# A change to a kernel

A Trainium2 kernel in Tile for eight cores. Each change is traced through the code before it is run; then its result is given, and at the end why.

## The inputs

From the reference program:

~~~python
kernel_name = 'mk_xattn_ffn_d1_seqx_r2_0ca223'
~~~

The reference program's inputs, by name, type and shape, before any split over the cores:

~~~text
x: bfloat16 [4, 1024, 1024]
ctx_1024: bfloat16 [4, 1024, 512]
L0_xattn_in_proj_w: bfloat16 [1024, 512]
L0_xattn_conv_w: bfloat16 [1024, 4]
L0_xattn_conv_b: bfloat16 [1024]
L0_xattn_x_proj_w: bfloat16 [64, 1024]
L0_xattn_dt_proj_w: bfloat16 [1024, 32]
L0_xattn_dt_proj_b: bfloat16 [1024]
L0_xattn_A_log: bfloat16 [1024, 16]
L0_xattn_D: bfloat16 [1024]
L0_ffn_W_base: bfloat16 [1024, 1024]
L0_ffn_b_base: bfloat16 [1024]
L0_ffn_W_router: bfloat16 [8, 1024]
L0_ffn_A_w: bfloat16 [8, 8, 1024]
L0_ffn_B_w: bfloat16 [8, 1024, 8]
~~~

## The kernel

This version passes the check below. Lines that stand in the diff are not repeated here, as marked.

~~~python
from contextlib import ExitStack
from concourse import mybir, bass
from concourse.libnrt import PhysicalAddress, get_dma_mask_from_physical, logical_to_physical_core_id
AF = mybir.ActivationFunctionType
ALU = mybir.AluOpType
# ... lines 6 to 13 stand in the diff
    b = ("core_a", "core_b")
    return {
        "x": (b, None, None),
        "ctx_1024": (b, None, None),
        "L0_xattn_in_proj_w": ("hbm", None),
        "L0_xattn_conv_w": ("hbm", None),
        "L0_xattn_conv_b": ("hbm",),
        "L0_xattn_x_proj_w": (None, "hbm"),
        "L0_xattn_dt_proj_w": ("hbm", None),
        "L0_xattn_dt_proj_b": ("hbm",),
        "L0_xattn_A_log": ("hbm", None),
        "L0_xattn_D": ("hbm",),
    }
def kernel(tc, ins, outs):
    with ExitStack() as ctx:
        _body(ctx, tc, ins, outs)
def _body(ctx, tc, ins, outs):
    nc = tc.nc
    out = outs[0]
    x = ins["x"]
    NCH = len(CHUNKS)
    TM = max(CHUNKS)
    pid = nc.sync.partition_id()
    pid2 = nc.partition_id(engines={ET.SP, ET.Pool})
    hs = nc.sync.snap(pid % 2)
    hn = nc.sync.snap(1 - hs)
    cst = ctx.enter_context(tc.sbuf_pool(name="cst", bufs=1))
    pa = ctx.enter_context(tc.sbuf_pool(name="pa", bufs=4))
    ph = ctx.enter_context(tc.sbuf_pool(name="ph", bufs=6))
    pc = ctx.enter_context(tc.sbuf_pool(name="pc", bufs=1))
    pw = ctx.enter_context(tc.sbuf_pool(name="pw", bufs=1))
    p2 = ctx.enter_context(tc.sbuf_pool(name="p2", bufs=2))
    psd = ctx.enter_context(tc.psum_pool(name="psd", bufs=2))
    psy = ctx.enter_context(tc.psum_pool(name="psy", bufs=2))
    psm = ctx.enter_context(tc.psum_pool(name="psm", bufs=2))
    def mm(out, lhsT, rhs, start, stop):
        nc.tensor.matmul(out, lhsT=lhsT, rhs=rhs, start=start, stop=stop, skip_group_check=True)
    ident = cst.tile([P, P], bf, name="ident")
    nc.gpsimd.memset(ident[:], 1.0)
    nc.gpsimd.affine_select(out=ident[:], in_=ident[:], pattern=[[1, P]], compare_op=ALU.is_equal,
                            fill=0.0, base=0, channel_multiplier=-1)
    ones = cst.tile([P, P], bf, name="ones")
    nc.vector.memset(ones[:], 1.0 / 1024.0)
    mhalf = cst.tile([P, 1], f32, name="mhalf")
    nc.vector.memset(mhalf[:], -0.5)
    ipn = ph.tile([P, 4, 512], bf, name="ipn", tag="h")
    nc.sync.dma_start(out=ipn[:], in_=ins["L0_xattn_in_proj_w"][:, :].rearrange("(j p) d -> p j d", p=P))
    ctxn = [ph.tile([P, 4, 512], bf, name=f"ctxn{g}", tag="h") for g in range(2)]
    for g in range(4):
        nc.sync.dma_start(out=ctxn[g // 2][:, (g % 2) * 2:(g % 2) * 2 + 2, :],
                          in_=ins["ctx_1024"][0, g * 256:(g + 1) * 256, :].rearrange("(j p) d -> p j d", p=P))
    cw16 = cst.tile([P, 4, 4], bf, name="cw16")
# ... lines 66 to 72 stand in the diff
    db16 = cst.tile([P, 4], bf, name="db16")
    nc.scalar.dma_start(out=db16[:], in_=ins["L0_xattn_dt_proj_b"][:].rearrange("(j p) -> p j", p=P))
    al16 = cst.tile([P, 4, 16], bf, name="al16")
# ... lines 76 to 98 stand in the diff
    for c in range(NCH):
        nb = CHUNKS[c] // 256
        for k in range(nb):
            blkof[(c, k)] = blk
            blk += 1
    def xnat_load(c, k):
        r0 = STARTS[c] + k * 128
        rows = bass.ds(hs * (CHUNKS[c] // 2) + r0, 128)
# ... lines 107 to 120 stand in the diff
    nc.vector.tensor_scalar(out=Af[:], in0=Aexp[:], scalar1=-1.0, scalar2=None, op0=ALU.mult)
    def evac(eng, out, in_):
        if eng == "A":
# ... lines 124 to 171 stand in the diff
    def z_silu(js):
        for j in js:
            nc.scalar.activation(out=sz[:, j, :], in_=sz[:, j, :], func=AF.Silu, scale=zrs[:, j:j + 1], bias=znb[:, j:j + 1])
# ... lines 175 to 294 stand in the diff
        for et in range(4):
            for n0 in range(0, 16, nn):
                PIECES.append((c, et, n0, nn))
    NP = len(PIECES)
    AT, HT, HP, PY = {}, {}, {}, {}
    def p_clear(i):
        if i >= NP:
            return
        c, et, n0, nn = PIECES[i]
        AT[i] = pa.tile([P, nn, CHUNKS[c]], f32, name="a", tag="a")
        nc.gpsimd.memset(AT[i][:, :, 0:1], 0.0)
    def p_exp(i):
        if i >= NP:
            return
# ... lines 309 to 315 stand in the diff
        c, et, n0, nn = PIECES[i]
        if c > 0 and n0 == 0:
            HP[(c, et)] = hp = p2.tile([P, 16], bf, name="hp", tag="hp")
# ... lines 319 to 325 stand in the diff
            HT[i] = ph.tile([P, nn, T], bf, name="h", tag="h")
        db = psd.tile([P, hn_, T], f32, name="db", tag="db")
# ... lines 328 to 335 stand in the diff
            out=HT[i][:, hf * hn_:(hf + 1) * hn_, :].rearrange("p n t -> p (n t)"),
            data0=AT[i][:, hf * hn_:(hf + 1) * hn_, :].rearrange("p n t -> p (n t)"),
            data1=db[:].rearrange("p n t -> p (n t)"), initial=0.0, op0=ALU.mult, op1=ALU.add)
    def p_mul(i):
        c, et, n0, nn = PIECES[i]
        T = CHUNKS[c]
        h = HT[i]
        if c < NCH - 1:
            nc.gpsimd.tensor_copy(out=S[c]["hl"][:, et, n0:n0 + nn].unsqueeze(2), in_=h[:, :, T - 1:T])
        eng = nc.vector if i in DVE_MUL else nc.gpsimd
        eng.tensor_tensor(out=h[:], in0=h[:], in1=S[c]["Cb"][:, n0:n0 + nn, :], op=ALU.mult)
    def p_sum(i):
        if not 0 <= i < NP:
            return
        c, et, n0, nn = PIECES[i]
# ... lines 351 to 357 stand in the diff
    def p_gate(i):
        if not 0 <= i < NP:
            return
        c, et, n0, nn = PIECES[i]
        T, c0 = CHUNKS[c], STARTS[c]
# ... lines 363 to 374 stand in the diff
    WS = {}
    def w_load(jp):
        half = jp // 2
        base = hs if half == 0 else hn
        r = bass.ds(base * 512 + (jp % 2) * 256, 256)
        WS[jp] = wn = ph.tile([P, 2, 1024], bf, name="wn", tag="h")
        for q, hv in ((0, hs), (1, hn)):
# ... lines 382 to 387 stand in the diff
            for k in range(4):
                for j in range(2):
                    nc.tensor.transpose(pt[:, k, j * P:(j + 1) * P], wn[:, j, (k2 * 4 + k) * P:(k2 * 4 + k + 1) * P], ident[:])
            evac("A", WT[:, k2 * 4:k2 * 4 + 4, jp * 256:(jp + 1) * 256], pt[:])
    def wr_load():
        WS["ran"] = ran = ph.tile([72, 1024], bf, name="ran", tag="h")
        for q, hv in ((0, hs), (1, hn)):
            nc.sync.dma_start(out=ran[0:8, q * 512:(q + 1) * 512], in_=ins["L0_ffn_W_router"][:, bass.ds(hv * 512, 512)])
            nc.sync.dma_start(out=ran[8:72, q * 512:(q + 1) * 512],
                              in_=ins["L0_ffn_A_w"][:, :, bass.ds(hv * 512, 512)].rearrange("e r d -> (e r) d"))
        WS["bwn"] = bwn = ph.tile([P, 8, 8, 8], bf, name="bwn", tag="h")
        for e in range(8):
            for q, hv in ((0, hs), (1, hn)):
                nc.sync.dma_start(out=bwn[:, q * 4:(q + 1) * 4, e, :],
                                  in_=ins["L0_ffn_B_w"][e, bass.ds(hv * 512, 512), :].rearrange("(j p) r -> p j r", p=P))
# ... lines 403 to 408 stand in the diff
            nc.tensor.transpose(pt[:, k, :], ran[:, k * P:(k + 1) * P], ident[0:72, 0:72])
        evac("A", WT[:, :, 1024:1096], pt[:])
        pt = psm.tile([64, 8, P], bf, name="ptb", tag="m")
        for ob in range(8):
# ... lines 413 to 418 stand in the diff
            for k in range(8):
                mm(pcs[:], ones[:], WT[:, k, g * 512:(g + 1) * 512], k == 0, k == 7)
            nc.scalar.activation(out=cs[:, g * 512:(g + 1) * 512], in_=pcs[0:1, :], func=AF.Copy, scale=1024.0)
        nc.sync.dma_start(out=Bw[65:66, :], in_=cs[:])
        pcs = psm.tile([P, 72], f32, name="pcs2", tag="m")
        for k in range(8):
# ... lines 425 to 436 stand in the diff
            for i in range(4):
# ... lines 438 to 445 stand in the diff
        for i in range(8):
            mm(pr[:, 0:73], x2[:, i, :], WT[:, i, 1024:1097], i == 0, False)
        for i in range(8):
            mm(pr[:, 73:74], sq[:, i, :], ones[:, 0:1], False, i == 7)
        ra = p2.tile([P, 74], f32, name="ra", tag="ra")
        nc.vector.tensor_copy(out=ra[:], in_=pr[:])
        nm = ra[:, 72:73]
        va = p2.tile([P, 2], f32, name="va", tag="va")
# ... lines 454 to 477 stand in the diff
        gs = p2.tile([P, 1], f32, name="gs", tag="gs")
# ... lines 479 to 494 stand in the diff
        for g in range(2):
            po = psm.tile([P, 512], f32, name="po2", tag="m")
# ... lines 497 to 562 stand in the diff
                p_exp(i + 2)
                p_carry(i + 1)
                p_scan(i, 0)
            p_sum(i - LAG)
            if i < NP:
                p_scan(i, 1)
                p_mul(i)
# ... lines 570 to 580 stand in the diff
~~~

## The check

Each version is built for the chip and then run in the instruction-level simulator with its race detector on. The run must end, and the outputs must be finite and agree with the reference within bounds. A version can fail by a data race, a semaphore race, a deadlock, NaN or inf, wrong values, a read of memory that it has not written, or a refusal by the build. The simulator fills memory that was never written with NaN and refuses most reads of bytes that still belong to an earlier tile. Tile gives a tile its slot at its first write; tiles of one tag take their slots in the order in which the code first writes them, while other ready work may be reordered; a deadlock over slots is found when the kernel is built. The race detector takes semaphore waits and drains, with what follows from them, as order. Queue order serves between TensorE's matmuls and transposes, except in the row-tile case below; on another engine it does not order a compute instruction's write after an earlier compute instruction's read, whatever the distance. It also counts as data races, when nothing orders them, two engines on one PSUM bank and 32-partition quadrant, reads included; two matmuls from different row tiles of one tiling mode into one bank and quadrant; and two Pool instructions in which different Q7 cores both read or both write the same 16 partitions, the cores being counted from each operand's start partition. A wait on an engine's compute instruction covers its earlier compute instructions. Most reads of SBUF or PSUM bytes last written under another tensor's name are refused, padding included.

## Change 1, to the kernel above

~~~diff
--- before.py
+++ after.py
@@ -6,8 +6,8 @@
 ET = mybir.EngineType
 bf = mybir.dt.bfloat16
 f32 = mybir.dt.float32
-CHUNKS = [256, 512, 256]
-STARTS = [0, 256, 768]
+CHUNKS = [512, 256, 256]
+STARTS = [0, 512, 768]
 L = 1024
 P = 128
 def input_shard_spec():
@@ -66,7 +66,7 @@
     nc.scalar.dma_start(out=cw16[:], in_=ins["L0_xattn_conv_w"][:, :].rearrange("(j p) k -> p j k", p=P))
     cb16 = cst.tile([P, 4], bf, name="cb16")
     nc.scalar.dma_start(out=cb16[:], in_=ins["L0_xattn_conv_b"][:].rearrange("(j p) -> p j", p=P))
-    xpn = cst.tile([64, 512], bf, name="xpn")
+    xpn = p2.tile([64, 512], bf, name="xpn", tag="ot")
     nc.scalar.dma_start(out=xpn[:], in_=ins["L0_xattn_x_proj_w"][:, :])
     dtn = cst.tile([P, 4, 32], bf, name="dtn")
     nc.scalar.dma_start(out=dtn[:], in_=ins["L0_xattn_dt_proj_w"][:, :].rearrange("(j p) r -> p j r", p=P))
@@ -76,23 +76,18 @@
     nc.scalar.dma_start(out=al16[:], in_=ins["L0_xattn_A_log"][:, :].rearrange("(j p) n -> p j n", p=P))
     D16 = cst.tile([P, 4], bf, name="D16")
     nc.scalar.dma_start(out=D16[:], in_=ins["L0_xattn_D"][:].rearrange("(j p) -> p j", p=P))
+    sz = cst.tile([P, 4, L], bf, name="sz")
+    for j in range(4):
+        nc.sync.dma_start(out=sz[:, j, :], in_=x[0, bass.ds(hs * 512 + j * P, P), :])
     ZR = P * 2048
-    ZMAP = [0, 1, 2, 3, 4, 5, 0, 1]
+    ZMAP = [0, 0, 0, 0, 0, 1, 2, 3]
     zer = ph.tile([P, 2048], bf, name="zer", tag="h")
     nc.gpsimd.memset(zer[:], 0.0)
-    zreg = []
-    for i in range(6):
-        zreg.append(nc.dram_tensor(f"zt{i}", [ZR + 2048], bf))
+    zreg = [nc.dram_tensor(f"zt{i}", [ZR + 2048], bf) for i in range(4)]
     zts = [zreg[k] for k in ZMAP]
-    cds = [nc.dram_tensor(f"cd{c}", [16, CHUNKS[c]], bf) for c in range(NCH)]
+    cds = nc.dram_tensor("cds", [16, L], bf)
     def zfill(i):
         nc.sync.dma_start(out=zreg[i][0:ZR].rearrange("(p f) -> p f", p=P), in_=zer[:])
-    zfill(0)
-    zfill(1)
-    sz = cst.tile([P, 4, L], bf, name="sz")
-    nc.sync.dma_start(out=sz[:], in_=x[0, bass.ds(hs * 512, 512), :].rearrange("(j p) t -> p j t", p=P))
-    for i in range(2, 6):
-        zfill(i)
     xnat = cst.tile([P, 4, 1024], bf, name="xnat")
     blk = 0
     blkof = {}
@@ -107,14 +102,10 @@
         b = blkof[(c, k)]
         nc.sync.dma_start(out=xnat[:, b, 0:512], in_=x[0, rows, bass.ds(hs * 512, 512)])
         nc.sync.dma_start(out=xnat[:, b, 512:1024], in_=x[0, rows, bass.ds(hn * 512, 512)])
-    cwf = cst.tile([P, 4, 4], f32, name="cwf")
-    nc.vector.tensor_copy(out=cwf[:], in_=cw16[:])
     cbf = cst.tile([P, 4], f32, name="cbf")
     nc.vector.tensor_copy(out=cbf[:], in_=cb16[:])
     dbf = cst.tile([P, 4], f32, name="dbf")
     nc.vector.tensor_copy(out=dbf[:], in_=db16[:])
-    Df = cst.tile([P, 4], f32, name="Df")
-    nc.vector.tensor_copy(out=Df[:], in_=D16[:])
     Aexp = cst.tile([P, 4, 16], f32, name="Aexp")
     nc.scalar.activation(out=Aexp[:], in_=al16[:], func=AF.Exp)
     Af = cst.tile([P, 4, 16], f32, name="Af")
@@ -124,48 +115,49 @@
             nc.scalar.activation(out=out, in_=in_, func=AF.Copy)
         else:
             nc.vector.tensor_copy(out=out, in_=in_)
+    cdg = cst.tile([P, 16, P], bf, name="cdg")
+    nc.gpsimd.affine_select(out=cdg[:], in_=cw16[:].rearrange("p j k -> p (j k)").unsqueeze(2).to_broadcast([P, 16, P]),
+                            pattern=[[0, 16], [1, P]], compare_op=ALU.is_equal, fill=0.0, base=0, channel_multiplier=-1)
+    Ddg = cst.tile([P, 4, P], bf, name="Ddg")
+    nc.gpsimd.affine_select(out=Ddg[:], in_=D16[:].unsqueeze(2).to_broadcast([P, 4, P]),
+                            pattern=[[0, 4], [1, P]], compare_op=ALU.is_equal, fill=0.0, base=0, channel_multiplier=-1)
     ipT = cst.tile([P, 4, 512], bf, name="ipT")
-    for dk in range(4):
-        pt = psm.tile([P, 512], bf, name="pt", tag="m")
-        for j in range(4):
-            nc.tensor.transpose(pt[:, j * P:(j + 1) * P], ipn[:, j, dk * P:(dk + 1) * P], ident[:])
-        evac("D", ipT[:, dk, :], pt[:])
-    ctxT = cst.tile([P, 4, L], bf, name="ctxT")
-    def ctx_tr(g):
+    def ip_tr():
+        pt = psd.tile([P, 4, 512], bf, name="pti", tag="db")
+        for dk in range(4):
+            for j in range(4):
+                nc.tensor.transpose(pt[:, dk, j * P:(j + 1) * P], ipn[:, j, dk * P:(dk + 1) * P], ident[:])
+            evac("A" if dk % 2 else "D", ipT[:, dk, :], pt[:, dk, :])
+    ctxT = pw.tile([P, 4, L], bf, name="ctxT", tag="wt")
+    def ctx_tr(g, e0, e1):
         for d2 in range(2):
             pt = psm.tile([P, 2, 2, P], bf, name="pt2", tag="m")
             for d in range(2):
                 dk = d2 * 2 + d
                 for j in range(2):
                     nc.tensor.transpose(pt[:, d, j, :], ctxn[g // 2][:, (g % 2) * 2 + j, dk * P:(dk + 1) * P], ident[:])
-            evac("A", ctxT[:, d2 * 2:d2 * 2 + 2, g * 256:(g + 1) * 256], pt[:].rearrange("p d j t -> p d (j t)"))
-    ctx_tr(0)
+            evac(e1 if d2 else e0, ctxT[:, d2 * 2:d2 * 2 + 2, g * 256:(g + 1) * 256], pt[:].rearrange("p d j t -> p d (j t)"))
     xpT = cst.tile([P, 4, 64], bf, name="xpT")
-    pt = psm.tile([P, 4, 64], bf, name="pt3", tag="m")
-    for j in range(4):
-        nc.tensor.transpose(pt[:, j, :], xpn[:, j * P:(j + 1) * P], ident[0:64, 0:64])
-    evac("A", xpT[:], pt[:])
     dtT = cst.tile([32, 512], bf, name="dtT")
-    pt = psm.tile([32, 512], bf, name="pt4", tag="m")
-    for j in range(4):
-        nc.tensor.transpose(pt[:, j * P:(j + 1) * P], dtn[:, j, :], ident[:])
-    evac("A", dtT[:], pt[:])
-    cdg = cst.tile([P, 4, 4, P], bf, name="cdg")
-    for j in range(4):
-        for k in range(4):
-            nc.vector.tensor_scalar(out=cdg[:, j, k, :], in0=ident[:], scalar1=cwf[:, j, k:k + 1], scalar2=None, op0=ALU.mult)
-    Ddg = cst.tile([P, 4, P], bf, name="Ddg")
-    for j in range(4):
-        nc.vector.tensor_scalar(out=Ddg[:, j, :], in0=ident[:], scalar1=Df[:, j:j + 1], scalar2=None, op0=ALU.mult)
+    def small_tr():
+        pt = psm.tile([P, 4, 64], bf, name="pt3", tag="m")
+        for j in range(4):
+            nc.tensor.transpose(pt[:, j, :], xpn[:, j * P:(j + 1) * P], ident[0:64, 0:64])
+        evac("D", xpT[:], pt[:])
+        pt = psm.tile([32, 512], bf, name="pt4", tag="m")
+        for j in range(4):
+            nc.tensor.transpose(pt[:, j * P:(j + 1) * P], dtn[:, j, :], ident[:])
+        evac("D", dtT[:], pt[:])
     zst = cst.tile([P, 4, 2, 6], f32, name="zst")
     zmv = cst.tile([P, 4, 2], f32, name="zmv")
     zrs = cst.tile([P, 4], f32, name="zrs")
     znb = cst.tile([P, 4], f32, name="znb")
-    def z_stats():
-        for j in range(4):
+    def z_stats(js):
+        for j in js:
             for k in range(2):
                 nc.vector.bn_stats(out=zst[:, j, k, :], in_=sz[:, j, k * 512:(k + 1) * 512])
             nc.vector.bn_aggr(out=zmv[:, j, :], in_=zst[:, j, :, :])
+    def z_fin():
         nc.vector.tensor_scalar(out=zrs[:], in0=zmv[:, :, 1], scalar1=1e-5, scalar2=None, op0=ALU.add)
         nc.gpsimd.tensor_tensor(out=zrs[:], in0=zrs[:], in1=mhalf[:, 0:1].to_broadcast([P, 4]), op=ALU.pow)
         nc.vector.scalar_tensor_tensor(out=znb[:], in0=zmv[:, :, 0], scalar=-1.0, in1=zrs[:], op0=ALU.mult, op1=ALU.mult)
@@ -175,120 +167,133 @@
     xdr = cst.tile([64, L], bf, name="xdr")
     ya = [cst.tile([P, 8, CHUNKS[c] // 2], bf, name=f"ya{c}") for c in range(NCH)]
     gat = nc.dram_tensor("gat", [4, L, 1024], bf)
-    WT = cst.tile([P, 8, 1097], bf, name="WT")
-    nc.gpsimd.memset(WT[:, :, 1096:1097], -1.0 / 1024.0)
+    WTH = {}
+    def wt_alloc():
+        WTH["w"] = WT = pw.tile([P, 8, 1097], bf, name="WT", tag="wt")
+        nc.gpsimd.memset(WT[:, :, 1096:1097], -1.0 / 1024.0)
     Bw = cst.tile([66, 1024], bf, name="Bw")
     CSb = cst.tile([P, 72], f32, name="CSb")
     nsend = 2 * sum(c // 256 for c in CHUNKS)
     cc = ctx.enter_context(tc.collective(
         replica_groups=[list(range(8))],
-        shared_outs=[xdr[:], gat[:, :, :]] + [t[:] for t in ya], sems=3 * NCH))
-    sem_x = cc.sems[0:NCH]
-    sem_y = cc.sems[NCH:2 * NCH]
-    sem_o = cc.sems[2 * NCH:3 * NCH]
+        shared_outs=[xdr[:], gat[:, :, :]] + [t[:] for t in ya], sems=3 + 2 * NCH + 1))
+    sem_x = cc.sems[0:3]
+    sem_y = cc.sems[3:3 + NCH]
+    sem_o = cc.sems[3 + NCH:]
     def dest(arm, peer):
         me = arm.logical % 8
         dphys = logical_to_physical_core_id(arm.logical - me + peer, arm.node_id_4 & 1, trn_type="TRN2")
         dpa = PhysicalAddress.from_phys(dphys)
         return dict(pid=dpa.pnc, routing_id=dpa.rid, dma_engine_mask=get_dma_mask_from_physical(arm.pa.phys, dphys))
     S = [dict() for _ in range(NCH)]
-    def fe_in(c, ets):
-        T, c0 = CHUNKS[c], STARTS[c]
-        s = S[c]
-        if 0 in ets:
-            s["xin"] = xin = ph.tile([P, 4, TM + 3], bf, name="xin", tag="h")
-            if c == 0:
-                nc.gpsimd.memset(xin[:, :, 0:3], 0.0)
-            else:
-                nc.gpsimd.tensor_copy(out=xin[:, :, 0:3], in_=S[c - 1]["halo"][:])
-        xin = s["xin"]
+    u = cst.tile([P, 4, L], bf, name="u")
+    dl = cst.tile([P, 4, L], bf, name="dl")
+    xT = cst.tile([P, 8, 512], bf, name="xT")
+    XI, XD, DU, DG = {}, {}, {}, {}
+    def fe_alloc(g):
+        XI[g] = xin = ph.tile([P, 4, 515], bf, name="xin", tag="h")
+        if g == 0:
+            nc.gpsimd.memset(xin[:, :, 0:3], 0.0)
+        else:
+            nc.gpsimd.tensor_copy(out=xin[:, :, 0:3], in_=halo[:])
+    halo = cst.tile([P, 4, 3], bf, name="halo")
+    def fe_in(g, o, N, ets, engs):
+        c0 = g * 512
         for et in ets:
-            pi = psm.tile([P, T], f32, name="pi", tag="m")
+            pi = psm.tile([P, N], f32, name="pi", tag="m")
             for dk in range(4):
-                mm(pi[:], ipT[:, dk, et * P:(et + 1) * P], ctxT[:, dk, c0:c0 + T], dk == 0, dk == 3)
-            evac("A", xin[:, et, 3:3 + T], pi[:])
-        if 3 in ets and c < NCH - 1:
-            s["halo"] = halo = p2.tile([P, 4, 3], bf, name="halo", tag="halo")
-            nc.gpsimd.tensor_copy(out=halo[:], in_=xin[:, :, T:T + 3])
-    def fe_conv(c, ets):
-        T, c0 = CHUNKS[c], STARTS[c]
-        s = S[c]
-        if 0 in ets:
-            s["u"] = pc.tile([P, 4, T], bf, name="u", tag=f"u{T}")
-        u, xin = s["u"], s["xin"]
+                mm(pi[:], ipT[:, dk, et * P:(et + 1) * P], ctxT[:, dk, c0 + o:c0 + o + N], dk == 0, dk == 3)
+            evac(engs[et % 2], XI[g][:, et, 3 + o:3 + o + N], pi[:])
+    def fe_halo():
+        nc.gpsimd.tensor_copy(out=halo[:], in_=XI[0][:, :, 512:515])
+    def fe_conv(g, o, N, ets):
+        c0 = g * 512 + o
         for et in ets:
-            pv = psm.tile([P, T], f32, name="pv", tag="m")
+            pv = psm.tile([P, N], f32, name="pv", tag="m")
             for k in range(4):
-                mm(pv[:], cdg[:, et, k, :], xin[:, et, k:k + T], k == 0, k == 3)
-            nc.scalar.activation(out=u[:, et, :], in_=pv[:], func=AF.Silu, bias=cbf[:, et:et + 1])
-    def fe_xd(c):
-        T, c0 = CHUNKS[c], STARTS[c]
-        u = S[c]["u"]
-        px = psm.tile([64, T], f32, name="px", tag="m")
+                mm(pv[:], cdg[:, et * 4 + k, :], XI[g][:, et, o + k:o + k + N], k == 0, k == 3)
+            nc.scalar.activation(out=u[:, et, c0:c0 + N], in_=pv[:], func=AF.Silu, bias=cbf[:, et:et + 1])
+    def fe_xd(g, o, N):
+        c0 = g * 512 + o
+        px = psm.tile([64, N], f32, name="px", tag="m")
         for et in range(4):
-            mm(px[:], xpT[:, et, :], u[:, et, :], et == 0, et == 3)
-        xd = p2.tile([64, TM], bf, name="xd", tag="xd", bufs=1)
-        evac("A", xd[:, 0:T], px[:])
-        S[c]["xd"] = xd
+            mm(px[:], xpT[:, et, :], u[:, et, c0:c0 + N], et == 0, et == 3)
+        if g not in XD:
+            XD[g] = p2.tile([64, 512], bf, name="xd", tag="xd", bufs=1)
+        evac("A", XD[g][:, o:o + N], px[:])
+    def fe_send(g, o, N, si):
+        c0 = g * 512 + o
         for arm in tc.SwitchCoreId([ET.Pool], n=256):
             me = arm.logical % 8
-            cc.remote_dma(xdr[:, c0:c0 + T], xd[:, 0:T], remote_sem=sem_x[c], **dest(arm, me ^ 1))
-    def fe_bc(c):
-        T, c0 = CHUNKS[c], STARTS[c]
-        nb = T // P
-        s = S[c]
-        xd = s["xd"]
-        cc.wait_inc(sem_x[c], 16, acquire=[xdr[:, c0:c0 + T]])
-        bc = p2.tile([64, TM], bf, name="bc", tag="bc", bufs=1)
-        nc.vector.tensor_tensor(out=bc[32:64, 0:T], in0=xd[32:64, 0:T], in1=xdr[32:64, c0:c0 + T], op=ALU.add)
-        diag = []
-        for j in range(nb):
-            zt = zts[c0 // P + j]
-            dst = zt[0:P * 2049].rearrange("(p f) -> p f", f=2049)[:, 0:2048].rearrange("p (n t) -> n p t", t=P)[:, :, 0]
-            nc.sync.dma_start(out=dst, in_=bc[32:48, j * P:(j + 1) * P])
-        for j in range(nb):
-            zt = zts[c0 // P + j]
-            dg = pc.tile([P, 2048], bf, name="dg", tag=f"dg{T}_{j}")
-            nc.sync.dma_start(out=dg[:], in_=zt[0:ZR].rearrange("(p f) -> p f", p=P))
-            diag.append(dg)
-        s["diag"] = diag
-        nc.sync.dma_start(out=cds[c][:, :], in_=bc[48:64, 0:T])
-        Cb = pc.tile([P, 16, T], bf, name="Cb", tag=f"Cb{T}")
-        nc.sync.dma_start(out=Cb[:], in_=cds[c][:, :].unsqueeze(0).to_broadcast([P, 16, T]))
-        s["Cb"] = Cb
-    def fe_dt(c):
-        T, c0 = CHUNKS[c], STARTS[c]
-        s = S[c]
-        xd, u = s["xd"], s["u"]
-        dl = pc.tile([P, 4, T], bf, name="dl", tag=f"dl{T}")
+            cc.remote_dma(xdr[:, c0:c0 + N], XD[g][:, o:o + N], remote_sem=sem_x[si], **dest(arm, me ^ 1))
+    def fe_recv(g, o, N, si):
+        c0 = g * 512 + o
+        cc.wait_inc(sem_x[si], 16, acquire=[xdr[:, c0:c0 + N]])
+    def fe_bsum(g):
+        c0 = g * 512
+        XD["bc"] = bc = p2.tile([64, 512], bf, name="bc", tag="bc", bufs=1)
+        nc.vector.tensor_tensor(out=bc[32:64, :], in0=XD[g][32:64, :], in1=xdr[32:64, c0:c0 + 512], op=ALU.add)
+    def fe_cst(g):
+        c0 = g * 512
+        nc.sync.dma_start(out=cds[:, c0:c0 + 512], in_=XD["bc"][48:64, :])
+    def fe_c(cs):
+        for c in cs:
+            T, cc0 = CHUNKS[c], STARTS[c]
+            S[c]["Cb"] = Cb = pc.tile([P, 16, T], bf, name="Cb", tag=["Cb0", "Cb1", "Cb0"][c])
+            q = 2048 // T
+            for n in range(0, 16, q):
+                nc.sync.dma_start(out=Cb[:, n:n + q, :], in_=cds[n:n + q, cc0:cc0 + T].unsqueeze(0).to_broadcast([P, q, T]))
+    def fe_bdma(js):
+        bc = XD["bc"]
+        for j in js:
+            dst = zts[j][0:P * 2049].rearrange("(p f) -> p f", f=2049)[:, 0:2048].rearrange("p (n t) -> n p t", t=P)[:, :, 0]
+            nc.sync.dma_start(out=dst, in_=bc[32:48, (j % 4) * P:(j % 4 + 1) * P])
+    def fe_bload(js):
+        for j in js:
+            DG[j] = dg = pc.tile([P, 2048], bf, name="dg", tag=f"dg{j % 6}")
+            nc.sync.dma_start(out=dg[:], in_=zts[j][0:ZR].rearrange("(p f) -> p f", p=P))
+    def fe_bsel():
+        pb = psm.tile([P, 4, 64], f32, name="pb", tag="m")
+        for j in range(4):
+            mm(pb[:, j, :], XD[0][:, j * P:(j + 1) * P], ident[0:64, 0:64], j == 0, False)
+            mm(pb[:, j, :], xdr[:, j * P:(j + 1) * P], ident[0:64, 0:64], False, True)
+        BT = p2.tile([P, 4, 16], bf, name="BT", tag="BT", bufs=1)
+        nc.vector.tensor_copy(out=BT[:], in_=pb[:, :, 32:48])
+        for j in range(4):
+            DG[j] = pc.tile([P, 2048], bf, name="dg", tag=f"dg{j}")
+        for n in range(0, 16, 8):
+            for j in range(4):
+                nc.gpsimd.affine_select(out=DG[j][:, n * P:(n + 8) * P].rearrange("p (n t) -> p n t", t=P),
+                                        in_=BT[:, j, n:n + 8].unsqueeze(2).to_broadcast([P, 8, P]),
+                                        pattern=[[0, 8], [1, P]], compare_op=ALU.is_equal, fill=0.0, base=0, channel_multiplier=-1)
+    def fe_dt(g, o, N):
+        c0 = g * 512 + o
         for et in range(4):
-            pd = psm.tile([P, T], f32, name="pd", tag="m")
-            mm(pd[:], dtT[:, et * P:(et + 1) * P], xd[0:32, 0:T], True, False)
-            mm(pd[:], dtT[:, et * P:(et + 1) * P], xdr[0:32, c0:c0 + T], False, True)
-            nc.scalar.activation(out=dl[:, et, :], in_=pd[:], func=AF.Softplus, bias=dbf[:, et:et + 1])
-        s["dl"] = dl
-        s["du"] = du = ph.tile([P, 4, TM], bf, name="du", tag="h")
+            pd = psm.tile([P, N], f32, name="pd", tag="m")
+            mm(pd[:], dtT[:, et * P:(et + 1) * P], XD[g][0:32, o:o + N], True, False)
+            mm(pd[:], dtT[:, et * P:(et + 1) * P], xdr[0:32, c0:c0 + N], False, True)
+            nc.scalar.activation(out=dl[:, et, c0:c0 + N], in_=pd[:], func=AF.Softplus, bias=dbf[:, et:et + 1])
+    def fe_du(g, o, N):
+        c0 = g * 512 + o
+        if g not in DU:
+            DU[g] = ph.tile([P, 4, 512], bf, name="du", tag="h")
         for et in range(4):
-            nc.vector.tensor_tensor(out=du[:, et, 0:T], in0=dl[:, et, :], in1=u[:, et, :], op=ALU.mult)
-    def fe_xT(c):
-        T = CHUNKS[c]
-        nb = T // P
-        s = S[c]
-        du, dl = s["du"], s["dl"]
-        s["xT"] = xT = pc.tile([P, nb, 512], bf, name="xT", tag=f"xT{T}")
-        for j0 in range(0, nb, 2):
-            pt = psm.tile([P, 2, 512], bf, name="ptx", tag="m")
-            for j in range(2):
-                for et in range(4):
-                    nc.tensor.transpose(pt[:, j, et * P:(et + 1) * P], du[:, et, (j0 + j) * P:(j0 + j + 1) * P], ident[:])
-            evac("A", xT[:, j0:j0 + 2, :], pt[:])
+            nc.vector.tensor_tensor(out=DU[g][:, et, o:o + N], in0=dl[:, et, c0:c0 + N], in1=u[:, et, c0:c0 + N], op=ALU.mult)
+    def fe_xT(g, j0, eng):
+        pt = psm.tile([P, 2, 512], bf, name="ptx", tag="m")
+        for j in range(2):
+            for et in range(4):
+                nc.tensor.transpose(pt[:, j, et * P:(et + 1) * P], DU[g][:, et, (j0 + j) * P:(j0 + j + 1) * P], ident[:])
+        evac(eng, xT[:, g * 4 + j0:g * 4 + j0 + 2, :], pt[:])
+    def fe_ac(c):
         if c > 0:
-            ac = p2.tile([P, 4, 16], f32, name="ac", tag="ac")
-            nc.vector.tensor_tensor(out=ac[:], in0=Af[:], in1=dl[:, :, 0:1].to_broadcast([P, 4, 16]), op=ALU.mult)
+            c0 = STARTS[c]
+            S[c]["ac"] = ac = p2.tile([P, 4, 16], f32, name="ac", tag="ac")
+            nc.vector.tensor_tensor(out=ac[:], in0=Af[:], in1=dl[:, :, c0:c0 + 1].to_broadcast([P, 4, 16]), op=ALU.mult)
             nc.scalar.activation(out=ac[:], in_=ac[:], func=AF.Exp)
-            s["ac"] = ac
-        s["hl"] = p2.tile([P, 4, 16], bf, name="hl", tag="hl")
-        s["yg"] = pw.tile([P, 2, 4, T // 2], bf, name="yg", tag="yg")
+    def sc_alloc(c):
+        S[c]["hl"] = p2.tile([P, 4, 16], bf, name="hl", tag="hl")
+        S[c]["yg"] = pw.tile([P, 2, 4, CHUNKS[c] // 2], bf, name="yg", tag="yg")
     PIECES = []
     for c in range(NCH):
         nn = 2048 // CHUNKS[c]
@@ -309,7 +314,7 @@
         c, et, n0, nn = PIECES[i]
         T = CHUNKS[c]
         for n in range(nn):
-            nc.scalar.activation(out=AT[i][:, n, 1:T], in_=S[c]["dl"][:, et, 1:T], func=AF.Exp, scale=Af[:, et, n0 + n:n0 + n + 1])
+            nc.scalar.activation(out=AT[i][:, n, 1:T], in_=dl[:, et, STARTS[c] + 1:STARTS[c] + T], func=AF.Exp, scale=Af[:, et, n0 + n:n0 + n + 1])
     def p_carry(i):
         if i >= NP:
             return
@@ -319,7 +324,6 @@
             nc.vector.tensor_tensor(out=hp[:], in0=S[c]["ac"][:, et, :], in1=S[c - 1]["hl"][:, et, :], op=ALU.mult)
     def p_scan(i, hf):
         c, et, n0, nn = PIECES[i]
-        s = S[c]
         T = CHUNKS[c]
         nb, hn_, per = T // P, nn // 2, 512 // T
         if hf == 0:
@@ -328,8 +332,8 @@
         for b in range(2):
             nA = n0 + hf * hn_ + b * per
             for j in range(nb):
-                mm(db[:, b * per:(b + 1) * per, j * P:(j + 1) * P], s["xT"][:, j, et * P:(et + 1) * P],
-                   s["diag"][j][:, nA * P:(nA + per) * P], j == 0, False)
+                mm(db[:, b * per:(b + 1) * per, j * P:(j + 1) * P], xT[:, STARTS[c] // P + j, et * P:(et + 1) * P],
+                   DG[STARTS[c] // P + j][:, nA * P:(nA + per) * P], j == 0, False)
             if c > 0:
                 mm(db[:, b * per:(b + 1) * per, 0:1], ident[:], HP[(c, et)][:, nA:nA + per].unsqueeze(2), False, True)
         nc.vector.tensor_tensor_scan(
@@ -351,7 +355,7 @@
         T = CHUNKS[c]
         if n0 == 0:
             PY[(c, et)] = py = psy.tile([P, T], f32, name="py", tag="y")
-            mm(py[:], Ddg[:, et, :], S[c]["u"][:, et, :], True, False)
+            mm(py[:], Ddg[:, et, :], u[:, et, STARTS[c]:STARTS[c] + T], True, False)
         py = PY[(c, et)]
         for n in range(nn):
             mm(py[:], ident[:], HT[i][:, n, :], False, n0 + n == 15)
@@ -363,12 +367,11 @@
         if n0 + nn == 16:
             nc.vector.tensor_tensor(out=S[c]["yg"][:, :, et, :], in0=PY[(c, et)][:].rearrange("p (a t) -> p a t", a=2),
                                     in1=sz[:, et, c0:c0 + T].rearrange("p (a t) -> p a t", a=2), op=ALU.mult)
-            if et == 3:
-                y_send(c)
-    def y_send(c):
-        T = CHUNKS[c]
+    def y_copy(c):
         yg = S[c]["yg"]
         nc.sync.dma_start(out=ya[c][:, 0:4, :], in_=yg[:, bass.ds(hs, 1), :, :].rearrange("p a e t -> p (a e) t"))
+    def y_send(c):
+        yg = S[c]["yg"]
         for arm in tc.SwitchCoreId([ET.Pool], n=256):
             me = arm.logical % 8
             cc.remote_dma(ya[c][:, 4:8, :], yg[:, 1 - me % 2, :, :], remote_sem=sem_y[c], **dest(arm, me ^ 1))
@@ -382,6 +385,7 @@
             nc.sync.dma_start(out=wn[:, :, q * 512:(q + 1) * 512],
                               in_=ins["L0_ffn_W_base"][r, bass.ds(hv * 512, 512)].rearrange("(j p) d -> p j d", p=P))
     def w_tr(jp):
+        WT = WTH["w"]
         wn = WS[jp]
         for k2 in range(2):
             pt = psm.tile([P, 4, 256], bf, name="ptw", tag="m")
@@ -403,6 +407,7 @@
         for q, hv in ((0, hs), (1, hn)):
             nc.sync.dma_start(out=Bw[64:65, q * 512:(q + 1) * 512], in_=ins["L0_ffn_b_base"][bass.ds(hv * 512, 512)].unsqueeze(0))
     def wr_tr():
+        WT = WTH["w"]
         ran, bwn = WS["ran"], WS["bwn"]
         pt = psm.tile([P, 8, 72], bf, name="ptr", tag="m")
         for k in range(8):
@@ -413,6 +418,7 @@
             nc.tensor.transpose(pt[:, ob, :], bwn[:, ob, :, :].rearrange("p e r -> p (e r)"), ident[:])
         nc.scalar.activation(out=Bw[0:64, :], in_=pt[:].rearrange("p a b -> p (a b)"), func=AF.Copy, scale=2.0)
     def w_cs():
+        WT = WTH["w"]
         cs = p2.tile([1, 1024], bf, name="cs", tag="ot")
         for g in range(2):
             pcs = psm.tile([P, 512], f32, name="pcs", tag="m")
@@ -425,12 +431,12 @@
             mm(pcs[:], ones[:], WT[:, k, 1024:1096], k == 0, k == 7)
         nc.scalar.activation(out=CSb[:], in_=pcs[:], func=AF.Copy, scale=1024.0)
     F = {}
-    def ffn_x2(c, k):
+    def ffn_x2(c, k, sqe="A"):
         b = blkof[(c, k)]
         f = F[(c, k)] = {}
         if k == 0:
             cc.wait_inc(sem_y[c], 16, acquire=[ya[c][:, 4:8, :]])
-        f["x2"] = x2 = p2.tile([P, 8, P], bf, name="x2", tag="x2", bufs=1)
+        f["x2"] = x2 = p2.tile([P, 8, P], bf, name="x2", tag="x2", bufs=2)
         f["sq"] = sq = p2.tile([P, 8, P], bf, name="sq", tag="sq", bufs=1)
         for g in range(2):
             pp = psm.tile([P, 4, P], f32, name="pp", tag="m")
@@ -438,8 +444,12 @@
                 mm(pp[:, i, :], xnat[:, b, (g * 4 + i) * P:(g * 4 + i + 1) * P], ident[:], i == 0, False)
             mm(pp[:], ident[:], ya[c][:, g * 4:(g + 1) * 4, k * P:(k + 1) * P], False, True)
             evac("A", x2[:, g * 4:(g + 1) * 4, :], pp[:])
-            nc.vector.tensor_tensor(out=sq[:, g * 4:(g + 1) * 4, :], in0=x2[:, g * 4:(g + 1) * 4, :], in1=x2[:, g * 4:(g + 1) * 4, :], op=ALU.mult)
-    def ffn_rt(c, k):
+            if sqe == "A":
+                nc.scalar.activation(out=sq[:, g * 4:(g + 1) * 4, :], in_=pp[:], func=AF.Square)
+            else:
+                nc.vector.tensor_tensor(out=sq[:, g * 4:(g + 1) * 4, :], in0=x2[:, g * 4:(g + 1) * 4, :], in1=x2[:, g * 4:(g + 1) * 4, :], op=ALU.mult)
+    def ffn_pr(c, k):
+        WT = WTH["w"]
         f = F[(c, k)]
         x2, sq = f["x2"], f["sq"]
         pr = psm.tile([P, 74], f32, name="pr", tag="m")
@@ -454,24 +464,28 @@
         nc.vector.scalar_tensor_tensor(out=va[:, 0:1], in0=nm, scalar=nm, in1=ra[:, 73:74], op0=ALU.mult, op1=ALU.subtract)
         nc.vector.tensor_scalar(out=va[:, 0:1], in0=va[:, 0:1], scalar1=0.0, scalar2=-1.0, op0=ALU.min, op1=ALU.mult)
         nc.vector.tensor_scalar(out=va[:, 0:1], in0=va[:, 0:1], scalar1=1e-5, scalar2=None, op0=ALU.add)
-        rs = va[:, 1:2]
-        nc.gpsimd.tensor_tensor(out=rs, in0=va[:, 0:1], in1=mhalf[:], op=ALU.pow)
         lc = p2.tile([P, 72], f32, name="lc", tag="lc")
         nc.vector.scalar_tensor_tensor(out=lc[:], in0=CSb[:], scalar=nm, in1=ra[:, 0:72], op0=ALU.mult, op1=ALU.add)
         m8 = p2.tile([P, 8], f32, name="m8", tag="m8")
         nc.vector.max(out=m8[:], in_=lc[:, 0:8])
         gw = p2.tile([P, 8], f32, name="gw", tag="gw")
         nc.vector.tensor_scalar(out=gw[:], in0=lc[:, 0:8], scalar1=m8[:, 0:1], scalar2=None, op0=ALU.subtract)
-        nc.scalar.activation(out=gw[:], in_=gw[:], func=AF.Exp, scale=rs)
-        f["gw"], f["m8"], f["lc"], f["rs"], f["nm"] = gw, m8, lc, rs, nm
-    def ffn_g(c, k):
+        f["gw"], f["m8"], f["lc"], f["rs"], f["nm"], f["va"] = gw, m8, lc, va[:, 1:2], nm, va
+    def ffn_rs(c, k):
         f = F[(c, k)]
-        f["t1"] = t1 = p2.tile([P, 1024], bf, name="t1", tag="sq", bufs=1)
-        for g in range(2):
-            po = psm.tile([P, 512], f32, name="po", tag="m")
-            for i in range(8):
-                mm(po[:], f["x2"][:, i, :], WT[:, i, g * 512:(g + 1) * 512], i == 0, i == 7)
-            nc.scalar.activation(out=t1[:, g * 512:(g + 1) * 512], in_=po[:], func=AF.Copy, scale=f["rs"])
+        nc.gpsimd.tensor_tensor(out=f["rs"], in0=f["va"][:, 0:1], in1=mhalf[:], op=ALU.pow)
+    def ffn_exp(c, k):
+        f = F[(c, k)]
+        nc.scalar.activation(out=f["gw"][:], in_=f["gw"][:], func=AF.Exp, scale=f["rs"])
+    def ffn_g(c, k, g):
+        WT = WTH["w"]
+        f = F[(c, k)]
+        if g == 0:
+            f["t1"] = p2.tile([P, 1024], bf, name="t1", tag="t1", bufs=1)
+        po = psm.tile([P, 512], f32, name="po", tag="m")
+        for i in range(8):
+            mm(po[:], f["x2"][:, i, :], WT[:, i, g * 512:(g + 1) * 512], i == 0, i == 7)
+        nc.scalar.activation(out=f["t1"][:, g * 512:(g + 1) * 512], in_=po[:], func=AF.Copy, scale=f["rs"])
     def ffn_gate(c, k):
         f = F[(c, k)]
         gw, m8, lc, rs, nm = f["gw"], f["m8"], f["lc"], f["rs"], f["nm"]
@@ -479,16 +493,18 @@
         nc.vector.scalar_tensor_tensor(out=gw[:], in0=lc[:, 0:8], scalar=m8[:, 1:2], in1=gw[:], op0=ALU.is_ge, op1=ALU.mult, accum_out=gs[:])
         nc.vector.reciprocal(out=gs[:], in_=gs[:])
         nc.vector.tensor_tensor(out=gs[:], in0=gs[:], in1=rs, op=ALU.mult)
-        hg = p2.tile([P, 66], bf, name="hg", tag="hg")
+        f["hg"] = hg = p2.tile([P, 66], bf, name="hg", tag="hg")
         nc.vector.memset(hg[:, 64:65], 1.0)
         nc.vector.tensor_tensor(out=hg[:, 65:66], in0=nm, in1=rs, op=ALU.mult)
         nc.vector.scalar_tensor_tensor(out=hg[:, 0:64].rearrange("p (e r) -> p e r", r=8), in0=lc[:, 8:72].rearrange("p (e r) -> p e r", r=8),
                                        scalar=gs[:, 0:1], in1=gw[:].unsqueeze(2).to_broadcast([P, 8, 8]), op0=ALU.mult, op1=ALU.mult)
+    def ffn_aug(c, k):
+        f = F[(c, k)]
         pg = psm.tile([66, P], bf, name="pg", tag="m")
-        nc.tensor.transpose(pg[:], hg[:], ident[:])
+        nc.tensor.transpose(pg[:], f["hg"][:], ident[:])
         f["aug"] = aug = p2.tile([66, P], bf, name="aug", tag="aug")
         evac("A", aug[:], pg[:])
-    def ffn_out(c, k):
+    def ffn_out(c, k, eng):
         f = F[(c, k)]
         b = blkof[(c, k)]
         f["ot"] = ot = p2.tile([P, 1024], bf, name="ot", tag="ot")
@@ -497,66 +513,108 @@
             mm(po[:], ident[:], xnat[:, b, g * 512:(g + 1) * 512], True, False)
             for i in range(4):
                 mm(po[:, i * P:(i + 1) * P], ya[c][:, g * 4 + i, k * P:(k + 1) * P], ident[:], False, False)
+            if eng == "A":
+                mm(po[:], ident[:], f["t1"][:, g * 512:(g + 1) * 512], False, False)
             mm(po[:], f["aug"][:], Bw[:, g * 512:(g + 1) * 512], False, True)
-            nc.vector.tensor_tensor(out=ot[:, g * 512:(g + 1) * 512], in0=po[:], in1=f["t1"][:, g * 512:(g + 1) * 512], op=ALU.add)
-    def o_send(c):
+            if eng == "A":
+                evac("A", ot[:, g * 512:(g + 1) * 512], po[:])
+            else:
+                nc.vector.tensor_tensor(out=ot[:, g * 512:(g + 1) * 512], in0=po[:], in1=f["t1"][:, g * 512:(g + 1) * 512], op=ALU.add)
+    def o_send(c, k):
         Tt = CHUNKS[c] // 2
         for arm in tc.SwitchCoreId([ET.Pool], n=256):
             me = arm.logical % 8
             bb, hh = me // 2, me % 2
-            for k in range(Tt // P):
-                r0 = STARTS[c] + hh * Tt + k * P
-                for q in range(2):
-                    col = (q ^ hh) * 512
-                    cc.remote_dma(gat[bb, r0:r0 + P, col:col + 512], F[(c, k)]["ot"][:, q * 512:(q + 1) * 512],
-                                  remote_sem=sem_o[c], **dest(arm, 0))
+            r0 = STARTS[c] + hh * Tt + k * P
+            for q in range(2):
+                col = (q ^ hh) * 512
+                cc.remote_dma(gat[bb, r0:r0 + P, col:col + 512], F[(c, k)]["ot"][:, q * 512:(q + 1) * 512],
+                              remote_sem=sem_o[blkof[(c, k)]], **dest(arm, 0))
     def store(c):
         T, c0 = CHUNKS[c], STARTS[c]
         with tc.If(pid2 == 0):
-            cc.wait_inc(sem_o[c], 2 * (T // 256) * (4 * 16 + 4 * 8), acquire=[gat[:, c0:c0 + T, :]])
+            for k in range(T // 256):
+                cc.wait_inc(sem_o[blkof[(c, k)]], 2 * (4 * 16 + 4 * 8), acquire=[gat[:, c0:c0 + T, :]])
             nc.sync.dma_start(out=out[:, c0:c0 + T, :], in_=gat[:, c0:c0 + T, :])
     DVE_MUL = {NP - 1}
     LAG = 3
+    def ffn_steps(hk, s0, c, k):
+        for d, fs in [(0, [lambda: ffn_x2(c, k)]),
+                      (1, [lambda: ffn_pr(c, k), lambda: ffn_rs(c, k)]),
+                      (2, [lambda: ffn_g(c, k, 0), lambda: ffn_exp(c, k)]),
+                      (3, [lambda: ffn_g(c, k, 1), lambda: ffn_gate(c, k)]),
+                      (4, [lambda: ffn_aug(c, k)]),
+                      (5, [lambda: ffn_out(c, k, "A")]),
+                      (6, [lambda: o_send(c, k)])]:
+            hk.setdefault(s0 + d, []).extend(fs)
+    AD = "AD"
     hooks = {
-        0: [lambda: z_silu([0, 1, 2, 3]), lambda: ctx_tr(1)],
-        1: [lambda: ctx_tr(2), lambda: ctx_tr(3)],
-        2: [lambda: fe_in(1, [0, 1]), lambda: fe_in(1, [2, 3])],
-        3: [lambda: fe_conv(1, [0, 1, 2, 3]), lambda: fe_xd(1)],
-        4: [lambda: fe_bc(1), lambda: xnat_load(0, 0)],
-        5: [lambda: fe_dt(1), lambda: fe_xT(1)],
-        6: [lambda: w_load(0), lambda: w_load(1)],
-        7: [lambda: w_tr(0)],
-        8: [lambda: w_tr(1), lambda: w_load(2), lambda: w_load(3)],
-        9: [lambda: w_tr(2)],
-        10: [lambda: w_tr(3)],
-        11: [lambda: wr_load()],
-        12: [lambda: wr_tr(), lambda: xnat_load(1, 0), lambda: xnat_load(1, 1), lambda: xnat_load(2, 0)],
-        13: [lambda: w_cs(), lambda: fe_in(2, [0, 1])],
-        14: [lambda: fe_in(2, [2, 3]), lambda: fe_conv(2, [0, 1, 2, 3]), lambda: fe_xd(2)],
-        15: [lambda: ffn_x2(0, 0)],
-        16: [lambda: ffn_rt(0, 0), lambda: fe_bc(2)],
-        17: [lambda: ffn_g(0, 0), lambda: ffn_gate(0, 0)],
-        18: [lambda: ffn_out(0, 0), lambda: o_send(0)],
-        19: [lambda: fe_dt(2), lambda: fe_xT(2)],
-        22: [lambda: store(0)],
-        27: [lambda: ffn_x2(1, 0)],
-        28: [lambda: ffn_rt(1, 0), lambda: ffn_g(1, 0), lambda: ffn_gate(1, 0)],
-        29: [lambda: ffn_out(1, 0), lambda: ffn_x2(1, 1)],
-        30: [lambda: ffn_rt(1, 1), lambda: ffn_g(1, 1), lambda: ffn_gate(1, 1)],
-        31: [lambda: ffn_out(1, 1), lambda: o_send(1)],
+        0: [lambda: fe_alloc(1), lambda: fe_in(1, 0, 512, [0], "AA")],
+        1: [lambda: fe_in(1, 0, 512, [1], "AA")],
+        2: [lambda: fe_in(1, 0, 512, [2], "AA")],
+        3: [lambda: fe_in(1, 0, 512, [3], "AA"), lambda: wt_alloc(), lambda: xnat_load(0, 0)],
+        4: [lambda: fe_conv(1, 0, 512, [0, 1, 2, 3]), lambda: z_silu([0, 1, 2, 3]), lambda: fe_xd(1, 0, 512)],
+        5: [lambda: fe_send(1, 0, 512, 2), lambda: w_load(0)],
+        6: [lambda: fe_recv(1, 0, 512, 2), lambda: w_load(1)],
+        7: [lambda: fe_bsum(1), lambda: fe_bdma([4, 5, 6, 7]), lambda: fe_bload([4, 5]), lambda: fe_cst(1), lambda: fe_c([1]), lambda: fe_dt(1, 0, 512), lambda: w_tr(0)],
+        8: [lambda: fe_du(1, 0, 512), lambda: w_load(2), lambda: w_tr(1)],
+        9: [lambda: fe_xT(1, 0, "A"), lambda: fe_xT(1, 2, "A"), lambda: w_load(3)],
+        10: [lambda: fe_ac(1), lambda: fe_ac(2), lambda: w_tr(2), lambda: xnat_load(0, 1)],
+        11: [lambda: w_tr(3), lambda: wr_load()],
+        13: [lambda: wr_tr()],
+        14: [lambda: w_cs()],
+        15: [lambda: sc_alloc(1)],
+        17: [],
+        18: [lambda: y_copy(0), lambda: xnat_load(1, 0), lambda: xnat_load(2, 0)],
+        19: [lambda: y_send(0), lambda: fe_bload([6, 7]), lambda: fe_c([2])],
+        23: [lambda: sc_alloc(2)],
+        26: [lambda: y_copy(1)],
+        27: [lambda: y_send(1)],
     }
-    with tc.manual_schedule(engines={ET.Activation, ET.Pool, ET.DVE, ET.PE}):
-        fe_in(0, [0, 1, 2, 3])
-        fe_conv(0, [0, 1, 2, 3])
-        fe_xd(0)
-        z_stats()
-        fe_bc(0)
-        fe_dt(0)
-        fe_xT(0)
+    ffn_steps(hooks, 21, 0, 0)
+    ffn_steps(hooks, 22, 0, 1)
+    ffn_steps(hooks, 29, 1, 0)
+    hooks.setdefault(31, []).append(lambda: store(0))
+    fe_c_state = {}
+    with tc.manual_schedule(engines={ET.Activation, ET.Pool, ET.DVE, ET.PE, ET.SP}):
+        ip_tr()
+        ctx_tr(0, "D", "A")
+        small_tr()
+        fe_alloc(0)
+        fe_in(0, 0, 256, [0, 1, 2, 3], AD)
+        ctx_tr(1, "D", "A")
+        fe_conv(0, 0, 256, [0, 1, 2, 3])
+        fe_xd(0, 0, 256)
+        fe_send(0, 0, 256, 0)
+        fe_in(0, 256, 256, [0, 1, 2, 3], "DD")
+        fe_halo()
+        fe_conv(0, 256, 256, [0, 1, 2, 3])
+        fe_xd(0, 256, 256)
+        fe_send(0, 256, 256, 1)
+        z_stats([0, 1])
+        fe_recv(0, 0, 256, 0)
+        fe_dt(0, 0, 256)
+        fe_du(0, 0, 256)
+        fe_xT(0, 0, "D")
+        fe_recv(0, 256, 256, 1)
+        fe_bsel()
+        fe_bsum(0)
+        fe_cst(0)
+        fe_c([0])
+        fe_dt(0, 256, 256)
+        fe_du(0, 256, 256)
+        fe_xT(0, 2, "D")
+        sc_alloc(0)
         for i in range(3):
             p_clear(i)
         p_exp(0)
         p_exp(1)
+        ctx_tr(2, "D", "D")
+        ctx_tr(3, "D", "D")
+        for i in range(4):
+            zfill(i)
+        z_stats([2, 3])
+        z_fin()
         for i in range(NP + LAG):
             if i < NP:
                 p_clear(i + 3)
@@ -570,11 +628,20 @@
             p_gate(i - LAG)
             for hk in hooks.get(i, []):
                 hk()
-        ffn_x2(2, 0)
-        ffn_rt(2, 0)
-        ffn_g(2, 0)
+        y_copy(2)
+        y_send(2)
+        for d in range(35, 40):
+            for hk in hooks.get(d, []):
+                hk()
+        ffn_x2(2, 0, "D")
+        ffn_pr(2, 0)
+        ffn_rs(2, 0)
+        ffn_exp(2, 0)
+        ffn_g(2, 0, 0)
         ffn_gate(2, 0)
-        ffn_out(2, 0)
-        o_send(2)
+        ffn_aug(2, 0)
+        ffn_g(2, 0, 1)
+        ffn_out(2, 0, "D")
+        o_send(2, 0)
         store(1)
         store(2)
~~~

### Trace

1. Hunks in order.
 - CHUNKS/STARTS become 512,256,256 / 0,512,768.
 - xpn moves to p2 tag "ot".
 - sz loads per j; ZMAP, four zreg and a single cds; cwf and Df go.
 - cdg and Ddg come from Pool affine_select; ip_tr uses psd tag "db"; ctxT shares pw tag "wt" with WT; z_stats is split.
 - Semaphores become 3 + 6 + 1 = 10. u, dl and xT are whole-length cst tiles. The fe_* functions work per 512 group. Cb0/Cb1 and dg0..dg5 are the pc tags, and fe_bsel is new.
 - p_exp, p_scan and p_sum index dl, xT, DG and u directly. y_copy is split from y_send.
 - FFN: x2 gets bufs=2, t1 gets its own tag "t1" with bufs=1, ffn_g is per half, ffn_out "A" reads t1 on TensorE, and o_send and sem_o are per block.
 - ffn_steps and the hook table are new; SP joins manual_schedule.

2. Piece arithmetic. c=0: nn = 2048//512 = 4, 16 pieces (0-15). c=1 and c=2: nn = 8, 8 pieces each (16-23, 24-31). NP = 32, and the loop runs i = 0..34. Hook 35 runs after it through `for d in range(35, 40)`. blkof yields 4 blocks and sem_o = sems[6:10] has 4 entries, so that closes.

3. Space, in bytes per partition, rounded to 32. cst about 66,240 (u, dl, xT 24,576; sz, xnat 16,384; ya 8,192; cdg and ipT 8,192; the rest). pc 16,384 + 8,192 + 6×4,096 = 49,152. pa 32,768. ph 6×4,128 = 24,768. pw 17,568 + 4,096 = 21,664. p2 about 17,600 (ot 4,096, x2 4,096, sq 2,048, t1 2,048, xd and bc 2,048, smaller ones). The sum is about 212,192 against 208 KiB = 212,992, the usable figure that the Trainium skill's SBUF page gives as approximate. It fits narrowly. PSUM: db 4,096 B × 2 slots = 4 banks, y 2, m 2, in all 8.

4. fe_bsel. XD[0] columns (K=64, M=128) times ident[0:64,0:64] gives a transpose into pb[:, j, :]. Only j == 0 starts; the Trainium skill's PSUM page says that this clears the bank's bits, so the later j first overwrite and then add. All 64 rows of XD[0] come from fe_xd, and xdr 0:512 follows two fe_recv. BT takes columns 32:48, the B rows. affine_select keeps t − p = 0, so DG[j][p, n·128+p] = B[n,p]. The DRAM path puts B at p·2049 + n·128 = p·2048 + (n·128 + p), the same place. Closed. Pool reads only SBUF here.

5. DG and Cb reuse. DG[6] and DG[7] take dg0 and dg1 at hook 19; their earlier readers end with p_scan(15) at i=15, and the new ones start at i=24. Cb0 for c=2 is loaded at hook 19, after p_mul(15). ctxT's last reader is fe_in(1,…,[3]) in hook 3, just before wt_alloc. Closed.

6. Tag "h", 6 slots. HT[i] lives from p_scan(i,0) to p_sum(i) at iteration i+3, so three older HTs are live when one is written. At i=7: HT4-6, HT7, wn0, wn1 = 6. At i=9: HT6-9, DU[1], wn2 = 6. At i=12 and 13: four HT plus ran and bwn = 6, and wr_tr frees two at hook 13. It never exceeds 6. Closed.

7. yg, one slot. yg0 is last written by p_gate(15) at i=18 and read at hooks 18 and 19; yg1 is first written by p_gate(17) at i=20. yg1 is read at hooks 26 and 27; yg2 is first written by p_gate(25) at i=28. Closed.

8. Semaphores. store waits `2 * (4 * 16 + 4 * 8)` per block on its own sem_o. The old wait was that amount times T//256 for all blocks of a chunk, so the counts agree. sem_x has one index for each of three sends.

9. FFN tiles across the two interleaved blocks `ffn_steps(hooks, 21, 0, 0)` and `ffn_steps(hooks, 22, 0, 1)`:
 - hook 21: x2(0,0)
 - hook 22: pr, rs (0,0); x2(0,1)
 - hook 23: g(0,0,0), exp(0,0); pr, rs (0,1)
 - hook 24: g(0,0,1), gate(0,0); g(0,1,0), exp(0,1)
 - hook 25: aug(0,0); g(0,1,1), gate(0,1)
 - hook 26: out(0,0); aug(0,1)
 - hook 27: o_send(0,0); out(0,1).
 x2 has two slots and two live tiles. sq has one slot: pr(0,0), its reader, is appended to hook 22 ahead of x2(0,1), its next writer. hg, aug and ot have two slots. These close.

10. Does t1 close the same way? `f["t1"] = p2.tile([P, 1024], bf, name="t1", tag="t1", bufs=1)` runs at g == 0. t1(0,0) is first written by ScalarE in hook 23. Its last reader is `mm(po[:], ident[:], f["t1"][:, g * 512:(g + 1) * 512], False, False)` in ffn_out(0,0,"A"), hook 26. t1(0,1) is first written in hook 24 by the `nc.scalar.activation(out=f["t1"]…)` of ffn_g(0,1,0). That write needs the only slot, which is free only after hook 26's matmuls.

11. Can the order bend? ET.Activation and ET.PE are both in `tc.manual_schedule(engines=…)`, so ScalarE's order is the written one. Behind the blocked t1(0,1) write stand exp(0,1), p_exp for iteration 25 and, in hook 25, `evac("A", aug[:], pg[:])` for aug(0,0). Hook 26's ffn_out(0,0) contains `mm(po[:], f["aug"][:], Bw…)` for g = 0, which needs that aug; it comes in TensorE's order ahead of the g = 1 read of t1(0,0). So the slot's release waits on TensorE past the aug matmul, that waits on ScalarE's aug evacuation, and that waits behind the t1(0,1) write, which waits for the release. This is a cycle.

12. Might another slot or path break it? The explicit bufs=1 overrides the pool's 2, in the form that "xd", "bc" and "sq" also use; nothing frees t1(0,0) earlier, since both halves are read only in ffn_out. A second, independent link exists: ffn_g(0,1,1) in hook 25 needs a psm "m" slot, and the po of ffn_g(0,1,0) is evacuated only by the blocked activation. The cycle depends on no timing and appears on every core.

13. Other places, briefly. (1,0) runs in hooks 29-35, alone, and (2,0) after it, so t1 would rotate properly there. p_carry(16) at i=15 reads ac from hook 10 and hl from p_mul 0-3. No race or value fault was found in the traced parts.

14. Ranking: the t1 slot cycle is certain on every schedule and is met while the build allocates slots, before anything runs. The narrow space total is the only other doubt, and its sum fits. The forecast is a deadlock over tag "t1" in p2, between hook 24's write and hook 26's read.

Verdict before the run: it deadlocks (chance of passing: 3 in 100).

### Result

The version deadlocked.

~~~text
concourse.bass_interp.DeadlockException: Deadlock detected!
Tile t1_2864 (needed by I-2874, InstActivation from kernel.py::488) is waiting for a slot of tag 't1' (without tag= or offset=, a tile's tag is its name) of pool 'p2' (bufs=1); all of that tag's slots are held by t1_2767.
Tile po_2920 (needed by I-2921, InstMatmult from kernel.py::50) is waiting for a slot of tag 'm' of pool 'psm' (bufs=2); all of that tag's slots are held by pg_2916, po_2865.
If the tiles on a line above must be live at the same time, raise bufs= for their tag or give some of them another tag.
Core 0, ins I-2875, InstActivation from kernel.py::479 deadlocked waiting for instruction I-2874, InstActivation from kernel.py::488 to start in instruction I-2875
Core 0, ins I-2878, InstActivation from kernel.py::317 deadlocked waiting for instruction I-2875, InstActivation from kernel.py::479 to start in instruction I-2878
Core 0, ins I-2879, InstActivation from kernel.py::317 deadlocked waiting for instruction I-2878, InstActivation from kernel.py::317 to start in instruction I-2879
Core 0, ins I-2880, InstActivation from kernel.py::317 deadlocked waiting for instruction I-2879, InstActivation from kernel.py::317 to start in instruction I-2880
Core 0, ins I-2919, InstActivation from kernel.py::115 deadlocked waiting 
~~~

## Trying a fix

Steps 10 and 11 found it: `t1_2864` of tag 't1' is t1(0,1), `t1_2767` is t1(0,0), and I-2874 is the blocked ScalarE write. The full 'm' slots follow. The cure tried puts the second block's ffn_g after ffn_out(0,0); step 3 leaves no 2,048 bytes for another slot.

~~~diff
--- before.py
+++ after.py
@@ -573,5 +573,5 @@
     }
     ffn_steps(hooks, 21, 0, 0)
-    ffn_steps(hooks, 22, 0, 1)
+    ffn_steps(hooks, 24, 0, 1)
     ffn_steps(hooks, 29, 1, 0)
     hooks.setdefault(31, []).append(lambda: store(0))
~~~

With start 24, ffn_g(0,1,0) falls in hook 26, appended after ffn_out(0,0), so t1's reads precede its rewrite in both engine orders. ffn_out(0,1) in hook 29 still precedes t1(1,0) in hook 31, and o_send(0,1) in hook 30 precedes store(0). The x2, sq and ot slots still rotate and no byte is added. The risks left are the narrow space total and a later fault that the build never reached. Chance of passing: 77 in 100.

The patched version passed the check.

The pass confirms that the build finds no slot cycle with the second block two hooks later, and that the space suffices; the patched version was not run on a chip. The patch cures the fault. It gives up two hooks of the overlap between blocks (0,0) and (0,1), which still share hooks 24 to 27.

## Why change 1 failed

The rule is the message's own, live tiles against bufs: where a one-slot tag's next tile is first written ahead of the last read of the tile before it, that read must not wait for the write or for anything queued behind it. Here the engines keep the written order, and the last read of t1(0,0) does wait for work behind the write of t1(0,1). Before the change t1 also had a single slot, under tag "sq", but each block's `ffn_out` stood ahead of the next block's `ffn_g`, as with `ffn_out(1, 0)` in hook 29 and `ffn_g(1, 1)` in hook 30.

On a chip. The build stops while the instructions are being ordered, so no program exists and nothing reaches a chip.

The trace in hindsight. Steps 10 and 11, which decide the case, hold. Step 12's psm link is the one the message shows TensorE stopped on, at I-2921, likely in `ffn_g(0,1,1)` and ahead of the aug matmul that step 11 follows; the other "m" slot was held by pg_2916, which step 12 did not mention. Step 3's total stands at about 212,192 bytes. The patched version leaves every tile's size and slot count as they were and passes, which settles the space doubt for the build.

To carry over. When a change interleaves two blocks of a pipeline on manually ordered engines, check for each tag how many tiles are live at once against its bufs, counting reads moved to a later stage. A first write that finds no free slot is harmless only if the last read that frees one waits for nothing queued behind that write; placing the write after that read in the written order, as the patch does, is the plain way to secure this.
